# A change to a kernel

A Trainium2 kernel in Tile. Each change is traced through the code before it is run; then its result is given, and at the end why.

## The inputs

From the reference program:

~~~python
kernel_name = 'mk_adaln_ffn_d1_seqx_r2_f89b1b'
~~~

The reference program's inputs, by name, type and shape:

~~~text
x: float32 [8, 1024, 512]
cond_512: float32 [8, 256]
L0_cond_weight: float32 [512, 512]
L0_cond_bias: float32 [512]
L0_cond_affine_w: float32 [512, 256]
L0_cond_affine_b: float32 [512]
L0_ffn_router_w: float32 [64, 512]
L0_ffn_e_bias: float32 [64]
L0_ffn_gate_w: float32 [64, 512, 256]
L0_ffn_up_w: float32 [64, 512, 256]
L0_ffn_down_w: float32 [64, 256, 512]
L0_ffn_sh_gate_w: float32 [512, 1024]
L0_ffn_sh_up_w: float32 [512, 1024]
L0_ffn_sh_down_w: float32 [1024, 512]
~~~

## The kernel

This version passes the check below. Parts that the changes do not touch are left out, as marked.

~~~python
from contextlib import ExitStack
import numpy as np
import concourse.bacc as bacc
import concourse.bass as bass
import concourse.tile as tile
from concourse import mybir
from concourse._compat import with_exitstack
from concourse.bass_utils import run_bass_kernel_spmd
F32 = mybir.dt.float32
F32R = mybir.dt.float32r
I32 = mybir.dt.int32
AF = mybir.ActivationFunctionType
ALU = mybir.AluOpType
AX = mybir.AxisListType
ET = mybir.EngineType
PSUM = bass.MemoryType.PSUM
IOA = bass.IndirectOffsetOnAxis
P = 128
B, L, C = 8, 1024, 512
N = B * L
WD = 256
E, K, H, HS = 64, 8, 256, 1024
G, EPG, TG = 8, 8, 4
TT = 512
NT = N // TT
NB = N // P
KC = C // P
HC = HS // P
QT = 512
NH = E
NP = E
NF = 85
NU = NF + NH // 4 + NP // 2
TBITS = 4
GROUPS = [(b, 1 << b) for b in range(TBITS - 1, -1, -1)]
NX = (1 << TBITS) - 1
NSB = (NU + NX) * 4
NE = NH + NP + NF + NX
NTRASH = 4 * P
BIG = 1.0e30
C_ID, C_TRI, C_CUM, C_ONE, C_IOTA = 0, 128, 256, 320, 448
C_GRP = C_IOTA + NH + NP + NF
C_END = C_GRP + 8
def _consts():
    c = np.zeros((P, C_END), np.float32)
    c[:, C_ID:C_ID + P] = np.eye(P)
    c[:, C_TRI:C_TRI + P] = -np.tril(np.ones((P, P)), -1)
    c[:E, C_CUM:C_CUM + E] = np.triu(np.ones((E, E)))
    c[:, C_ONE:C_ONE + P] = 1.0
    c[:, C_IOTA:C_END] = np.concatenate([np.arange(NH), NH + 2 * np.arange(NP), NH + 2 * NP + 4 * np.arange(NF), 4 * np.arange(8)])[None, :]
    return c
@with_exitstack
def body(ctx, tc, xT, x, condT, wT, vecs, affT, rwT, ebias, wexp, shgu, shdn, cst, out):
    nc = tc.nc
    V, S, PE, GP, SP = nc.vector, nc.scalar, nc.tensor, nc.gpsimd, nc.sync
    def sub(o, a, b):
        V.tensor_tensor(o, a, b, ALU.subtract)
    def split(hi, lo, src):
        S.copy(hi, src)
        sub(lo, src, hi.bitcast(F32))
    y_d = nc.dram_tensor("y_d", [N + NTRASH, C], F32).ap()
    yT_d = nc.dram_tensor("yT_d", [NT, P, KC * TT], F32).ap()
    NR = N // P
    tab_d = nc.dram_tensor("tab_d", [E * NR + 4, 2 * P], F32).ap()
    places = tab_d.rearrange("r (s w) -> (r s) w", w=2)
    pp = ctx.enter_context(tc.tile_pool(name="pp", bufs=1, reuse_waits="tile"))
    cs = pp.tile([P, C_END], F32, name="cs")
    ident = cs[:, C_ID:C_ID + P]
    ones = cs[:, C_ONE:C_ONE + P]
    idr = pp.tile([P, P], F32R, name="idr")
    oner = pp.tile([P, P], F32R, name="oner")
    trir = pp.tile([P, P], F32R, name="trir")
    tokw = pp.tile([P, 2 * NSB], F32, name="tokw")
    slot_tok, slot_w = tokw[:, :NSB].bitcast(I32), tokw[:, NSB:]
    iexp = pp.tile([1, NE], I32, name="iexp")
    tbit = pp.tile([P, 8], I32, name="tbit")
    dctx = ExitStack()
    rctx, cctx = ExitStack(), ExitStack()
    FIRST = dict(xg=8, wg=2, wd=2, gh=1, gl=1, xh=1, xl=1)
    RX, ROC, RXG = 2, 6, 12
    sw = rctx.enter_context(tc.tile_pool(name="sw", bufs=1, side="right", reuse_waits="tile"))
    rp = rctx.enter_context(tc.tile_pool(name="rp", bufs=1, side="right", reuse_waits="tile"))
    yp = dctx.enter_context(tc.tile_pool(name="yp", bufs=6, reuse_waits="tile"))
    hp = dctx.enter_context(tc.tile_pool(name="hp", bufs=2, reuse_waits="tile"))
    psg = dctx.enter_context(tc.tile_pool(name="psg", bufs=3, space=PSUM, reuse_waits="tile"))
    score = rp.tile([P, NB, E], F32, name="score")
    mask = rp.tile([P, NB // 8, E, 8], F32R, name="mask")
    ebb = rp.tile([P, E], F32, name="ebb")
# ... lines 89 to 91 left out
    def gate_up(j, c):
        yh, yl = ys[j]
        pr = []
        for q in range(2):
            p_ = psg.tile([P, TT], F32, name="gu")
            n = 0
            for k in range(KC):
                for w_, y_ in ((guh[c], yh), (guh[c], yl), (gul[c], yh)):
                    PE.matmul(p_, lhsT=w_[:, q * KC + k], rhs=y_[k], start=n == 0, stop=n == 3 * KC - 1)
                    n += 1
            pr.append(p_)
        hb[j, c] = pr
    def hidden(j, c):
        pr = hb[j, c]
        h = hp.tile([P, TT], F32, name="h", bufs=1)
        hh = hp.tile([P, TT], F32R, name="hh")
        hl = hp.tile([P, TT], F32R, name="hl")
        S.activation(h, pr[0], AF.Silu)
        V.tensor_tensor(h, h, pr[1], ALU.mult)
        split(hh, hl, h)
        hb[j, c] = (hh, hl)
    gur = {}
    def fetch_gu(hc, stage, bufs):
        gur[hc] = stage.tile([P, 2 * KC, P], F32, name="gur", bufs=bufs)
        SP.dma_start(gur[hc], shgu[hc])
    def load_gu(hc):
        raw = gur.pop(hc)
        guh[hc] = sw_of(hc).tile([P, 2 * KC, P], F32R, name=f"guh{hc}")
        gul[hc] = sw_of(hc).tile([P, 2 * KC, P], F32R, name=f"gul{hc}")
        split(guh[hc], gul[hc], raw)
    pools = {}
    def sw_of(hc):
        return sw if hc < len(GUA) else pools["swb"]
    NBC = 8
    BURST = 8
    MA = 1
    GUA = (1, 2, 13)
    rank0 = rp.tile([P, NBC, G, G], F32, name="rank0")
    ebase = rp.tile([P, E], F32, name="ebase")
    erow = rp.tile([E, 1], F32, name="erow")
    block = rp.tile([P, P], F32, name="block")
    four = rp.tile([P, P], F32, name="four")
    four0 = rp.tile([P, 1], F32, name="four0")
    V.memset(rank0, 0.0)
    def route_mask(c):
        bs = slice(c * NBC, (c + 1) * NBC)
        sb = rp.tile([P, NBC, E], F32, name="sb")
        e1 = rp.tile([P, NBC, E], F32, name="e1")
        V.tensor_tensor(sb, score[:, bs], ebb.unsqueeze(1).to_broadcast([P, NBC, E]), ALU.add)
        s4 = sb.rearrange("p b (g j) -> p (b g) j", j=EPG)
        e4 = e1.rearrange("p b (g j) -> p (b g) j", j=EPG)
        NG = NBC * G
        m1 = rp.tile([P, NG], F32, name="m1")
        m2 = rp.tile([P, NG], F32, name="m2")
        cn = rp.tile([P, NG], F32, name="cn")
        V.tensor_reduce(m1, s4, axis=AX.X, op=ALU.max)
        yield 1.3
        V.tensor_tensor(e4, s4, m1.unsqueeze(2).to_broadcast([P, NG, EPG]), ALU.is_equal)
        V.tensor_reduce(cn, e4, axis=AX.X, op=ALU.add)
        yield 1.3
        V.scalar_tensor_tensor(e4, e4, -BIG, s4, ALU.mult, ALU.add)
        V.tensor_reduce(m2, e4, axis=AX.X, op=ALU.max)
        yield 1.3
        V.tensor_scalar(cn, cn, 1.5, -BIG, ALU.is_lt, ALU.mult)
        V.tensor_tensor(cn, cn, m1, ALU.add)
        V.tensor_tensor(m2, m2, cn, ALU.max)
        V.tensor_tensor(m1, m1, m2, ALU.add)
        gs = m1.rearrange("p (b g) -> p b g", g=G)
        for g in range(G):
            if g:
                V.tensor_tensor(rank0[:, :, g, :g], gs[:, :, :g], gs[:, :, g:g + 1].to_broadcast([P, NBC, g]), ALU.is_ge)
            if g < G - 1:
                V.tensor_tensor(rank0[:, :, g, g + 1:], gs[:, :, g + 1:], gs[:, :, g:g + 1].to_broadcast([P, NBC, G - 1 - g]), ALU.is_gt)
            if g == 3:
                yield 0.8
        yield 0.8
        V.tensor_reduce(cn, rank0.rearrange("p b g j -> p (b g) j"), axis=AX.X, op=ALU.add)
        V.tensor_scalar(cn, cn, TG - 0.5, -BIG, ALU.is_gt, ALU.mult)
        yield 1
        V.tensor_tensor(s4, s4, cn.unsqueeze(2).to_broadcast([P, NG, EPG]), ALU.add)
        yield 0.7
        v8 = rp.tile([P, NBC, 8], F32, name="v8")
        for b in range(NBC):
            V.max(v8[:, b], sb[:, b])
            V.match_replace(e1[:, b], v8[:, b], sb[:, b], -2.0 * BIG)
            if b == NBC // 2:
                yield 1.2
        yield 1.2
        V.tensor_scalar(mask[:, c].rearrange("p e b -> p b e"), e1, -1.5 * BIG, None, ALU.is_lt)
        yield 0.7
    with ExitStack() as actx:
        wa = actx.enter_context(tc.tile_pool(name="wa", bufs=1, reuse_waits="tile"))
        xa = actx.enter_context(tc.tile_pool(name="xa", bufs=2, reuse_waits="tile"))
        psa = actx.enter_context(tc.tile_pool(name="psa", bufs=1, space=PSUM, reuse_waits="tile"))
        xs, xhl, st = {}, {}, {}
        af = xa.tile([P, 2, C], F32, name="af", tag="yf")
        SP.dma_start(af, affT.rearrange("(k p) o -> p k o", p=P))
        cd = wa.tile([P, 2, B], F32, name="cd")
        S.dma_start(cd, condT.rearrange("(k p) b -> p k b", p=P))
        vc = wa.tile([P, 2, KC], F32, name="vc")
        S.dma_start(vc, vecs)
        wr = xa.tile([P, KC, C], F32, name="wr", tag="yf")
        wv = wT.rearrange("(k p) o -> k p o", p=P)
        def load_x(j):
            xs[j] = [xa.tile([P, TT], F32, name="xr", bufs=6) for _ in range(KC)]
            for k in range(KC):
                SP.dma_start(xs[j][k], xT[j, :, k * TT:(k + 1) * TT])
        xs[0] = [xa.tile([P, TT], F32, name="xr", bufs=6) for _ in range(KC)]
        for k in range(KC):
            SP.dma_start(wr[:, k], wv[k])
            S.dma_start(xs[0][k], xT[0, :, k * TT:(k + 1) * TT])
        rr = wa.tile([P, KC, E], F32, name="rr")
        SP.dma_start(rr, rwT.rearrange("(k p) e -> p k e", p=P))
        SP.dma_start(cs, cst)
        SP.dma_start(ebb, ebias.to_broadcast([P, E]))
        wh = wa.tile([P, KC, C], F32R, name="wh")
        wl = wa.tile([P, KC, C], F32R, name="wl")
        rhl = wa.tile([P, KC, 2, E], F32R, name="rhl")
        dc = wa.tile([P, KC, B], F32, name="dc")
        sty = wa.tile([P, KC, B], F32, name="sty")
        sty2 = wa.tile([P, KC, B], F32, name="sty2")
        w2 = xa.tile([P, KC, C], F32, name="w2", tag="yt")
        def styles():
            ps0 = [psa.tile([P, n, B], F32, name="ps0", tag="py", bufs=3) for n in (1, KC - 1)]
            for m in range(KC):
                for k in range(2):
                    PE.matmul(ps0[m > 0][:, max(m - 1, 0)], lhsT=af[:, k, m * P:(m + 1) * P], rhs=cd[:, k], start=k == 0, stop=k == 1)
            for k in range(KC):
                S.copy(wh[:, k], wr[:, k])
                if k < 2:
                    ks = slice(0, 1) if k == 0 else slice(1, KC)
                    n = ks.stop - ks.start
                    V.scalar_tensor_tensor(sty[:, ks], ps0[k], 1.0 / 16.0, vc[:, 1, ks].unsqueeze(2).to_broadcast([P, n, B]), ALU.mult, ALU.add)
                split_x(0, k)
                sub(wl[:, k], wr[:, k], wh[:, k].bitcast(F32))
                if k == 1:
                    V.tensor_tensor(sty2, sty, sty, ALU.mult)
                GP.tensor_tensor(w2[:, k], wr[:, k], wr[:, k], ALU.mult)
        def demodulation():
            ps1 = psa.tile([P, KC, B], F32, name="psm")
            for m in range(KC):
                for k in range(KC):
                    PE.matmul(ps1[:, m], lhsT=w2[:, k, m * P:(m + 1) * P], rhs=sty2[:, k], start=k == 0, stop=k == KC - 1)
            vv = wa.tile([P, KC, B], F32, name="vv")
            t0 = wa.tile([P, KC, B], F32, name="t0")
            V.tensor_scalar(vv, ps1, 1.0e-8, None, ALU.add)
            S.activation(t0, vv, AF.Sqrt)
            V.reciprocal(dc, t0)
            V.tensor_tensor(t0, dc, dc, ALU.mult)
            V.tensor_tensor(t0, t0, vv, ALU.mult)
            V.tensor_scalar(t0, t0, -0.5, 1.5, ALU.mult, ALU.add)
            V.tensor_tensor(dc, dc, t0, ALU.mult)
        z = xa.tile([P, C], F32, name="z", tag="yt")
        V.memset(z, 0.0)
        for r in range(NTRASH // P):
            SP.dma_start(y_d[N + r * P:N + (r + 1) * P], z)
            SP.dma_start(out[N + r * P:N + (r + 1) * P], z)
        def split_x(j, k):
            b = j * TT // L
            if k == 0:
                xhl[j] = ([], [])
            h = xa.tile([P, TT], F32R, name="xh", bufs=6)
            l = xa.tile([P, TT], F32R, name="xl", bufs=6)
            S.activation(h, xs[j][k], AF.Copy, scale=sty[:, k, b:b + 1])
            V.scalar_tensor_tensor(l, xs[j][k], sty[:, k, b:b + 1], h.bitcast(F32), ALU.mult, ALU.subtract)
            xhl[j][0].append(h)
            xhl[j][1].append(l)
        pys = {}
        def cond_to(j, m):
            if m == 0:
                st[j] = (xa.tile([P, KC, TT], F32, name="yf"), [], [])
            for l_, name in zip(st[j][1:], ("yh", "yl")):
                l_.append(yp.tile([P, TT], F32R, name=name))
            pys[j, m] = psg.tile([P, TT], F32, name="gu") if j == 0 and m == KC - 1 else psa.tile([P, TT], F32, name="py", bufs=3)
        def cond(j, m, k):
            hs, ls = xhl[j]
            for n, (w_, x_) in enumerate(((wh, hs), (wh, ls), (wl, hs))):
                PE.matmul(pys[j, m], lhsT=w_[:, k, m * P:(m + 1) * P], rhs=x_[k], start=k == 0 and n == 0, stop=k == KC - 1 and n == 2)
        def cond_out(j, m):
            b = j * TT // L
            yf, yh, yl = st[j]
            py = pys.pop((j, m))
            S.activation(yf[:, m], py, AF.Identity, bias=vc[:, 0, m:m + 1], scale=dc[:, m, b:b + 1])
            V.tensor_scalar(yf[:, m], yf[:, m], 256.0, -256.0, ALU.min, ALU.max)
            S.copy(yh[m], yf[:, m])
        def cond_lo(j, m):
            yf, yh, yl = st[j]
            sub(yl[m], yf[:, m], yh[m].bitcast(F32))
            rows(j, m)
            if j < NT - 1:
                SP.dma_start(yT_d[j, :, m * TT:(m + 1) * TT], yf[:, m])
        lts = {}
        def logits(j):
            yf, yh, yl = st[j]
            plt = psa.tile([P, TT], F32, name="plt")
            n = 0
            for k in range(KC):
                for y_ in (yh, yl):
                    PE.matmul(plt, lhsT=rhl[:, k].rearrange("p a e -> p (a e)"), rhs=y_[k], start=n == 0, stop=n == 2 * KC - 1)
                    n += 1
            lts[j] = xa.tile([P, TT], F32, name="lt")
            S.copy(lts[j], plt)
        yts = {}
        def rows(j, m):
            if m == 0:
                yts[j] = xa.tile([P, TT // 32, KC, 32], F32, name="yt")
            yt = yts[j]
            V.transpose(yt[:, :, m], st[j][0][:, m].rearrange("p (t a) -> p t a", a=32))
            if m == KC - 1:
                for q in range(4):
                    SP.dma_start(
                        y_d[j * TT:(j + 1) * TT, q * P:(q + 1) * P].rearrange("(t a) c -> a t c", a=32),
                        yt[32 * q:32 * q + 32].rearrange("p t m b -> p t (m b)"),
                    )
        def scores(j):
            plg = psa.tile([P, 4, 2, E], F32, name="psm")
            for s in range(4):
                PE.transpose(plg[:, s].rearrange("p a e -> p (a e)"), lts[j][:, s * P:(s + 1) * P], ident)
            lg = xa.tile([P, 4, E], F32, name="lg")
            S.copy(lg, plg[:, :, 0])
            V.tensor_tensor(lg, lg, plg[:, :, 1], ALU.add)
            S.activation(score[:, 4 * j:4 * j + 4], lg, AF.Sigmoid)
            scored[0] += 4
            del st[j]
            del lts[j]
        def early_masks():
            for c in range(MA):
                while scored[0] < (c + 1) * NBC:
                    yield
                for _ in route_mask(c):
                    yield
        scored = [0]
        mgen = early_masks()
        pat = tokw[:, :8 * P]
        pati = xa.tile([P, 4 * P], I32, name="pati", tag="lt")
        GP.iota(pati, pattern=[[1, 4 * P]], base=N, channel_multiplier=0)
        GP.memset(pat, 0.0)
        V.tensor_copy(pat.rearrange("p (s w) -> p w s", w=2)[:, 0], pati)
        def ramp(n, *args, **kw):
            t = xa.tile([P, N * K // P], I32, name="ramp", tag="lt")
            GP.iota(t[:, :n], *args, **kw)
            return t[:, :n]
        def constants():
            t = xa.tile([P, N * K // P], I32, name="ramp", tag="lt")
            GP.iota(t.rearrange("p (b k) -> p b k", k=K), pattern=[[P, NB], [0, K]], base=0, channel_multiplier=1)
            V.tensor_copy(tokw[:, :2 * N * K // P].rearrange("p (s w) -> p w s", w=2)[:, 0], t)
            V.tensor_copy(ebase, ramp(E, pattern=[[N, E]], base=0, channel_multiplier=0))
            V.tensor_copy(erow, ramp(1, pattern=[[0, 1]], base=-E * NR, channel_multiplier=NR)[:E])
            t = ramp(P, pattern=[[1, P]], base=0, channel_multiplier=0)
            V.tensor_copy(block, t)
            V.tensor_scalar(t, t, 3, None, ALU.bitwise_and)
            V.tensor_copy(four, t)
            t = ramp(1, pattern=[[0, 1]], base=0, channel_multiplier=1)
            V.tensor_scalar(t, t, 3, None, ALU.bitwise_and)
            V.tensor_scalar(four0, t, float(E * NR), None, ALU.add)
        def clear(r):
            SP.dma_start(
                tab_d[:E * NR].rearrange("(p r f) w -> p r (f w)", p=P, f=4)[:, 2 * r:2 * r + 2],
                pat.unsqueeze(1).to_broadcast([P, 2, 8 * P]),
            )
            if r == 0:
                SP.dma_start(tab_d[E * NR:].rearrange("(a r) w -> a (r w)", a=1), pat[0:1])
        with tc.manual_schedule(engines={ET.PE, ET.Activation, ET.DVE}):
            styles()
            load_x(1)
            for m in range(KC):
                cond_to(0, m)
            for k in range(KC):
                if k == KC - 1:
                    for q in range(KC):
                        split_x(1, q)
                    demodulation()
                for m in range(KC):
                    cond(0, m, k)
            for m in range(KC):
                cond_out(0, m)
                if m:
                    cond_lo(0, m - 1)
            V.tensor_copy(idr, ident)
            V.tensor_copy(oner, ones)
            V.tensor_copy(trir, cs[:, C_TRI:C_TRI + P])
            split(rhl[:, :, 0], rhl[:, :, 1], rr)
            for j in range(1, NT):
                more = j + 1 < NT
                if more:
                    load_x(j + 1)
                if j in GUA:
                    fetch_gu(GUA.index(j), xa, 1)
                if 3 <= j < 7:
                    clear(j - 3)
                if j == 9:
                    constants()
                for m in range(KC):
                    cond_to(j, m)
                    for k in range(KC):
                        cond(j, m, k)
                    for k in ((0,), (1,), (), (2, 3))[m] if more else ():
                        split_x(j + 1, k)
                    cond_out(j, m)
                    cond_lo(j - (m == 0), (m - 1) % KC)
                    if m == 1 and j >= 2:
                        scores(j - 2)
                    elif j >= 3 and m % 2 == 0:
                        next(mgen, None)
                logits(j - 1)
                if j in GUA:
                    load_gu(GUA.index(j))
            cond_lo(NT - 1, KC - 1)
            ys[NT - 1] = st[NT - 1][1:]
            gate_up(NT - 1, 0)
            scores(NT - 2)
            hidden(NT - 1, 0)
            logits(NT - 1)
            scores(NT - 1)
            for _ in mgen:
                pass
    wg, wd = [None] * 3, [None] * 3
    gh, gl, dh, dl, hh, hl = ([None] * 2 for _ in range(6))
    xh, xl = [None] * RX, [None] * RX
    hf, oc, xg = [None] * 3, [None] * ROC, [None] * RXG
    pt, po, pg = [None] * 2, [None] * 2, [None] * 4
    kinds = [
        (wg, [P, 2048], F32, "wg"), (wd, [P, 1024], F32, "wd"), (xg, [P, C], F32R, "xg"),
        (gh, [P, 2048], F32R, "gh"), (gl, [P, 2048], F32R, "gl"), (xh, [P, KC, QT], F32R, "xh"), (xl, [P, KC, QT], F32R, "xl"),
        (dh, [P, 1024], F32R, "dh"), (dl, [P, 1024], F32R, "dl"), (hh, [P, 2, QT], F32R, "hh"), (hl, [P, 2, QT], F32R, "hl"),
        (hf, [P, QT], F32, "hf"), (oc, [P, C], F32, "oc"),
    ]
    pkinds = [(pt, [P, KC, P], F32R, "pt"), (pg, [P, QT], F32, "pg"), (po, [P, C], F32, "po")]
    def allot(pool, kinds, most):
        for lst, shape, dt, name in kinds:
            for q in range(min(len(lst), most.get(name, len(lst)) if most else len(lst))):
                if lst[q] is None and (not most or name in most):
                    lst[q] = pool.tile(shape, dt, name=f"{name}{q}")
    class Unit:
        def __init__(self, unit, block, nb, i):
            self.unit, self.block, self.nb, self.i = unit, block, nb, i
            self.kind = {1: 0, 4: 1, 2: 2}[nb]
            self.q, self.xq, self.e = i % 2, i % RX, None
    held = {}
    line = [None]
    def queued(i_):
        i_ = getattr(i_, "ins", i_)
        if line[0] is not None:
            tc.add_manual_dep(i_, line[0].name, mybir.DependencyInfo(mybir.DependencyClass.NoSync, mybir.DependencyReason.DATA), reason="the order of GpSimd's transfers")
        line[0] = i_
        return i_
    def pt_of(g):
        return pt[g % 2 if pt[1] is not None else 0]
    def load(u, a):
        if u.e is None:
            u.e = SP.value_load(iexp[0:1, u.unit:u.unit + 1], min_val=0, max_val=E - 1)
        dst, lo, n = ((wg, 0, 2048), (wd, 2048, 1024))[a]
        src = wexp[bass.ds(u.e, 1), :, lo:lo + n].rearrange("a p f -> p (a f)")
        had = held.get((u.kind, a))
        held[u.kind, a] = u.e
        if had is None:
            SP.dma_start(dst[u.kind], src)
        else:
            SP.dma_start(dst[u.kind], src, cond=u.e != had)
    def gather(u, s, g):
        queued(GP.indirect_dma_start(xg[g % RXG].bitcast(F32), None, y_d, IOA(slot_tok[:, u.block + s:u.block + s + 1], 0)))
    def turn_x(u, s, g):
        for k in range(KC):
            PE.transpose(pt_of(g)[:, k], xg[g % RXG][:, k * P:(k + 1) * P], idr)
    def x_hi(u, s, g):
        S.copy(xh[u.xq][:, :, s * P:(s + 1) * P], pt_of(g).bitcast(F32))
    def x_lo(u, s, g):
        sl = slice(s * P, (s + 1) * P)
        sub(xl[u.xq][:, :, sl], pt_of(g).bitcast(F32), xh[u.xq][:, :, sl].bitcast(F32))
    def w_hi(u, c):
        a, sl = (gh, slice(c * 1024, (c + 1) * 1024)) if c < 2 else (dh, slice(0, 1024))
        S.copy(a[u.q][:, sl], (wg, wg, wd)[c][u.kind][:, sl])
    def w_lo(u, c):
        h_, l_, sl = (gh, gl, slice(c * 1024, (c + 1) * 1024)) if c < 2 else (dh, dl, slice(0, 1024))
        sub(l_[u.q][:, sl], (wg, wg, wd)[c][u.kind][:, sl], h_[u.q][:, sl].bitcast(F32))
    def part(u, o, m, out):
        n, w = 0, u.nb * P
        for k in range(KC):
            c = 1024 * o + k * H + m * P
            for w_, x_ in ((gh, xh), (gh, xl), (gl, xh)):
                PE.matmul(out, lhsT=w_[u.q][:, c:c + P], rhs=x_[u.xq][:, k, :w], start=n == 0, stop=n == 3 * KC - 1)
                n += 1
    def half(u, i, out):
        n = 0
        for k in (0, 1) if i == 0 else (2, 3):
            for x_, w_ in ((xh, gh), (xl, gh), (xh, gl)):
                wv = w_[u.q].rearrange("p (o k h) -> p k o h", o=2, k=KC)
                PE.matmul(out.rearrange("p (o h) -> p o h", o=2), lhsT=x_[u.xq][:, k, :P], rhs=wv[:, k], start=n == 0 and i == 0, stop=n == 5 and i == 1)
                n += 1
    def turn_h(u, f, b):
        for m in range(2):
            PE.transpose(pg[b % 4][:, m * P:(m + 1) * P], hf[f % 3][:, m * P:(m + 1) * P], ident)
    def down_c(u, s, d):
        n = 0
        for k in range(2):
            for h_, w_ in ((hh, dh), (hh, dl), (hl, dh)):
                PE.matmul(po[d % 2], lhsT=h_[u.q][:, k, s * P:(s + 1) * P], rhs=w_[u.q][:, k * C:(k + 1) * C], start=n == 0, stop=n == 5)
                n += 1
    def weigh(u, s, d):
        S.mul(oc[d % ROC], po[d % 2], slot_w[:, u.block + s:u.block + s + 1])
    def scatter(u, s, d):
        i_ = queued(GP.indirect_dma_start(out, IOA(slot_tok[:, u.block + s:u.block + s + 1], 0), oc[d % ROC], None, compute_op=ALU.add))
        u.sent = getattr(u, "sent", [])
        for p in u.sent:
            tc.declare_no_dep(i_, p, reason="a unit's rows differ")
        u.sent.append(i_)
    class Task:
        def __init__(self, eng, dur, lag, due, do, after):
            self.eng, self.dur, self.lag, self.due, self.do = eng, dur, lag, due, do
            self.after = [p for p in after if p is not None]
            self.left, self.then, self.ready, self.start = 0, [], 0.0, None
    DOWN = {1: (-8.5, 1.0), 2: (0.0, 4.2), 4: (3.4, 5.4)}
    TURN = {1: (9.9, 1.0), 2: (1.4, 3.4), 4: (16.6, 0.0)}
    def plan(units):
        tasks, T = [], {}
        def add(key, eng, dur, lag, due, do, *after):
            t = Task(eng, dur, lag, due, do, after)
            T[key] = t
            tasks.append(t)
            return t
        get = T.get
        ng = nb_ = nf_ = nd = 0
        bank, hfs, gts, dns = {}, {}, {}, {}
        last_of = {}
        at = 0.0
        gu_len = {1: 2 * 1.37, 2: 4 * 1.45, 4: 4 * 2.73}
        for n, u in enumerate(units):
            w = u.nb * P
            i, kind = u.i, u.kind
            lw = last_of.get(kind)
            last_of[kind] = i
            due = at
            for a in range(2):
                before = [T[lw, x, 2 if a else c] for x in ("wh", "wl") for c in ((0, 1) if a == 0 else (2,))] if lw is not None else []
                add((i, "load", a), "SP", 0.1, 12.0 if a == 0 else 8.0, due - 22 + 4 * a, lambda u=u, a=a: load(u, a), *before)
            for c in range(2):
                add((i, "wh", c), "ACT", 1.08, 0.15, due - 4.8 + 2.2 * c, lambda u=u, c=c: w_hi(u, c), T[i, "load", 0], get((i - 2, "gu")))
                add((i, "wl", c), "DVE", 1.22, 0.15, due - 3.7 + 2.2 * c, lambda u=u, c=c: w_lo(u, c), T[i, "wh", c], get((i - 2, "gu")))
            xlo = []
            for s in range(u.nb):
                g = ng
                ng += 1
                t0 = due - TURN[u.nb][0] - (u.nb - 1 - s) * TURN[u.nb][1]
                gts[g] = (i, "turn", s)
                add((i, "gather", s), "POOL", 1.3, 4.5, t0 - 9, lambda u=u, s=s, g=g: gather(u, s, g), get(gts.get(g - RXG)))
                add((i, "turn", s), "PE", 0.34, 0.45, t0, lambda u=u, s=s, g=g: turn_x(u, s, g), T[i, "gather", s], get(("xlo", g - 2)))
                add((i, "xh", s), "ACT", 0.62, 0.15, t0 + 0.6, lambda u=u, s=s, g=g: x_hi(u, s, g), T[i, "turn", s], get((i - RX, "gu")))
                xlo.append(add((i, "xl", s), "DVE", 0.69, 0.15, t0 + 1.3, lambda u=u, s=s, g=g: x_lo(u, s, g), T[i, "xh", s], get((i - RX, "gu"))))
                T["xlo", g] = xlo[-1]
            lo = []
            hq = [T[i - 2, "down", s] for s in range(units[n - 2].nb)] if n >= 2 else []
            def wait_bank(b):
                return [bank[b - 4]] if b >= 4 else []
            def wait_hf(f):
                return hfs.get(f - 3, [])
            if u.nb == 1:
                b, f = nb_, nf_
                nb_, nf_ = nb_ + 2, nf_ + 1
                g0 = add((i, "gu0"), "PE", 1.37, 0.1, due, lambda u=u, b=b: half(u, 0, pg[b % 4]), *xlo, T[i, "wl", 0], T[i, "wl", 1], *wait_bank(b))
                g1 = add((i, "gu"), "PE", 1.37, 0.5, due + 1.37, lambda u=u, b=b: half(u, 1, pg[b % 4]), g0)
                si = add((i, "si"), "ACT", 0.37, 0.15, due + 3.0, lambda b=b, f=f: S.activation(hf[f % 3][:, :256], pg[b % 4][:, :256], AF.Silu), g1, *wait_hf(f))
                mu = add((i, "mu"), "DVE", 0.40, 0.15, due + 3.4, lambda b=b, f=f: V.tensor_tensor(hf[f % 3][:, :256], hf[f % 3][:, :256], pg[b % 4][:, 256:], ALU.mult), si)
                bank[b] = mu
                th = add((i, "th"), "PE", 0.3, 0.5, due + 3.9, lambda u=u, f=f, b=b: turn_h(u, f, b + 1), mu, *wait_bank(b + 1))
                o_ = lambda a, u=u: a[u.q][:, :, :P]
                p_ = lambda b=b: pg[(b + 1) % 4][:, :256].rearrange("p (m s) -> p m s", m=2)
                h_ = add((i, "hh"), "ACT", 0.37, 0.15, due + 4.6, lambda o_=o_, p_=p_: S.copy(o_(hh), p_()), th, *hq)
                l_ = add((i, "hl"), "DVE", 0.40, 0.15, due + 5.0, lambda o_=o_, p_=p_: sub(o_(hl), p_(), o_(hh).bitcast(F32)), h_, *hq)
                bank[b + 1] = l_
                hfs[f] = [th]
                lo = [l_]
                ddue = due + 5.6
            elif u.nb == 2:
                b, f = nb_, nf_
                nb_, nf_ = nb_ + 2, nf_ + 1
                prev = []
                for o in range(2):
                    for m in range(2):
                        p = add((i, "gu") if o and m else (i, "gu", o, m), "PE", 1.45, 0.5, due + 1.45 * (2 * o + m),
                                lambda u=u, o=o, m=m, b=b: part(u, o, m, pg[(b + o) % 4][:, m * 256:(m + 1) * 256]),
                                *xlo, T[i, "wl", o], *(wait_bank(b + o) if m == 0 else []), *prev)
                        prev = [p]
                    if o == 0:
                        si = add((i, "si"), "ACT", 0.61, 0.15, due + 3.2, lambda b=b, f=f: S.activation(hf[f % 3], pg[b % 4], AF.Silu), p, *wait_hf(f))
                        bank[b] = si
                mu = add((i, "mu"), "DVE", 0.69, 0.15, due + 6.1, lambda b=b, f=f: V.tensor_tensor(hf[f % 3], hf[f % 3], pg[(b + 1) % 4], ALU.mult), si, p)
# ... lines 578 to 616 left out
            at += gu_len[u.nb] + u.nb * (0.34 + 1.37) + (0.3 if u.nb == 1 else 0)
        return tasks, T
    def arrange(tasks, done=()):
        for t in tasks:
# ... lines 621 to 627 left out
        def finish_(t, end):
            for x in t.then:
                x.left -= 1
                x.ready = max(x.ready, end)
                if x.left == 0 and x.start is None:
                    open_[x.eng].append(x)
# ... lines 634 to 659 left out
        assert all(t.start is not None for t in tasks)
        return order
    units, count = [], [0, 0, 0]
    want = (NH, NP, NF)
# ... lines 664 to 677 left out
    with ExitStack() as bctx:
        pools["swb"] = bctx.enter_context(tc.tile_pool(name="swb", bufs=1, reuse_waits="tile"))
        xb = bctx.enter_context(tc.tile_pool(name="xb", bufs=2, reuse_waits="tile"))
        psb = bctx.enter_context(tc.tile_pool(name="psb", bufs=1, space=PSUM, reuse_waits="tile"))
        sbt = rctx.enter_context(tc.tile_pool(name="sbt", bufs=1, side="right", reuse_waits="tile"))
        psr = rctx.enter_context(tc.tile_pool(name="psr", bufs=1, space=PSUM, side="right", reuse_waits="tile"))
        dnh, dnl = {}, {}
        def fetch_dn(hc):
            gur["d", hc] = xb.tile([P, C], F32, name="dnr", tag="gur")
            SP.dma_start(gur["d", hc], shdn[hc * P:(hc + 1) * P])
        def load_dn(hc):
            raw = gur.pop(("d", hc))
            dnh[hc] = pools["swb"].tile([P, C], F32R, name=f"dnh{hc}")
            dnl[hc] = pools["swb"].tile([P, C], F32R, name=f"dnl{hc}")
            split(dnh[hc], dnl[hc], raw)
        HOP = None
        def route_slots():
            ps = psr.tile([P, 512], F32, name="ps")
            twa = tokw[:, :2 * N * K // P].rearrange("p (c b k w) -> p c b k w", b=8, k=K, w=2)
            burst, landed = [], []
            upto = None
            for c in range(NB // NBC):
                if c >= MA:
                    yield from route_mask(c)
                so = sbt.tile([P, E, 8], F32R, name="so")
                d1 = sbt.tile([P, E, 8], F32, name="d1")
# ... lines 704 to 707 left out
                upto = sbt.tile([P, E], F32R, name="upto", bufs=2)
                V.tensor_copy(upto, so[:, :, 7].bitcast(F32))
                def over():
                    PE.matmul(ps, lhsT=oner, rhs=so.rearrange("p e b -> p (e b)"), start=True, stop=False)
                    PE.matmul(ps, lhsT=trir, rhs=mask[:, c].rearrange("p e b -> p (e b)"), start=False, stop=True)
                later.append(over)
                yield HOP
                sc = rp.tile([P, E, 8], F32, name="sc", tag="sb")
                V.tensor_tensor(sc, ps.rearrange("p (e b) -> p e b", b=8), ebase.unsqueeze(2).to_broadcast([P, E, 8]), ALU.add)
                V.tensor_tensor(sc, sc, mask[:, c].bitcast(F32), ALU.mult)
                yield 1.4
                mv = sc.rearrange("p e b -> p b e")
                p8 = sbt.tile([P, 8, 8], F32, name="p8")
# ... lines 721 to 723 left out
                w8 = sbt.tile([P, 8, 8], F32, name="w8")
                for k in range(K):
                    q = rp.tile([P, 8, E], F32, name="q", tag="e1")
# ... lines 727 to 730 left out
                ws = sbt.tile([P, 8], F32, name="ws")
# ... lines 732 to 736 left out
                ad = sbt.tile([P, 8, K], I32, name="ad", bufs=3)
                V.tensor_scalar(ad, p8, -1.0, None, ALU.add)
                yield 1.0
                for b in range(8):
                    for k in range(K):
                        i_ = GP.indirect_dma_start(places, IOA(ad[:, b, k:k + 1], 0), tw[:, b, k], None)
                        i_ = getattr(i_, "ins", i_)
                        if len(burst) == BURST:
                            landed[:], burst[:] = burst, []
                        for p in landed:
                            tc.add_manual_dep(i_, p.name, mybir.DependencyInfo(mybir.DependencyClass.Sync, mybir.DependencyReason.DATA), reason="bursts of writes")
# ... lines 748 to 753 left out
            ecnt = sbt.tile([E, 8], F32, name="ecnt")
            eci = sbt.tile([E, 4], I32, name="eci")
            ed = sbt.tile([E, E], F32, name="ed", tag="d1")
            V.tensor_tensor(ed, ps[:E, :E], ident[:E, :E], ALU.mult)
            V.tensor_reduce(ecnt[:, 0:1], ed, axis=AX.X, op=ALU.add)
            V.tensor_scalar(ecnt[:, 0:1], ecnt[:, 0:1], float(P - 1), None, ALU.add)
            V.tensor_copy(eci[:, 0:1], ecnt[:, 0:1])
            V.tensor_scalar(eci[:, 0:1], eci[:, 0:1], 7, None, ALU.logical_shift_right)
            V.tensor_scalar(eci[:, 1:2], eci[:, 0:1], 2, None, ALU.logical_shift_right)
            V.tensor_scalar(eci[:, 2:3], eci[:, 0:1], 1, 1, ALU.logical_shift_right, ALU.bitwise_and)
            V.tensor_scalar(eci[:, 3:4], eci[:, 0:1], 1, None, ALU.bitwise_and)
            V.tensor_copy(ecnt[:, 1:4], eci[:, 1:4])
            def cumulate():
                PE.matmul(ps[:E, 1:4], lhsT=cs[:E, C_CUM:C_CUM + E], rhs=ecnt[:, 1:4], start=True, stop=True)
                PE.matmul(ps[:, 4:7], lhsT=ones[:E], rhs=ecnt[:, 1:4], start=True, stop=True)
            later.append(cumulate)
            yield HOP
            ti = sbt.tile([P, 8], I32, name="ti")
            tf = sbt.tile([P, 4], F32, name="tf")
            tb = sbt.tile([P, 8], I32, name="tb")
            gp = sbt.tile([P, 8], F32, name="gp")
# ... lines 775 to 779 left out
            V.tensor_copy(tf[:, 1:2], ti[:, 3:4])
            V.tensor_scalar(ti[:, 4:5], ps[:, 4:5], tf[:, 1:2], float(-NU), ALU.add, ALU.add)
            V.tensor_scalar(ti[:, 5:6], ti[:, 4:5], 0, None, ALU.max)
            yield 1.8
            V.tensor_scalar(tbit[:, TBITS:TBITS + 1], ti[:, 5:6], 1, None, ALU.min)
            for b in range(TBITS - 1, -1, -1):
                V.tensor_scalar(tbit[:, b:b + 1], ti[:, 5:6], b, 1, ALU.logical_shift_right, ALU.bitwise_and)
                V.tensor_scalar(tb[:, b:b + 1], ti[:, 5:6], b + 1, b + 1, ALU.logical_shift_right, ALU.logical_shift_left)
            yield 1.5
# ... lines 789 to 792 left out
            g2 = sbt.tile([E, 8], F32, name="g2")
            ex = sbt.tile([E, NX], F32, name="ex")
# ... lines 795 to 800 left out
            ic = sbt.tile([E, NE], F32, name="ic", tag="so")
# ... lines 802 to 808 left out
            ie = sbt.tile([1, 2, NE], F32, name="ie", tag="d1")
            V.tensor_scalar(ie[:, 0], ps[:1, 192:192 + NE], E - 0.5, -float(E), ALU.is_gt, ALU.mult)
            V.tensor_tensor(ie[:, 1], ie[:, 0], ps[:1, 192:192 + NE], ALU.add)
            V.tensor_scalar(ie[:, 0], ie[:, 1], E - 0.5, -float(E), ALU.is_gt, ALU.mult)
            V.tensor_tensor(ie[:, 1], ie[:, 0], ie[:, 1], ALU.add)
            V.tensor_scalar(iexp, ie[:, 1], float(E - 1), None, ALU.min)
            yield HOP
            lim = sbt.tile([E, 3, 3], F32, name="lim")
            size, ends = (4.0, 2.0, 1.0), (4, 5, 6)
            for r in range(3):
                V.tensor_copy(lim[:, r, 1:2], ecnt[:, ends[r]:ends[r] + 1])
                V.scalar_tensor_tensor(lim[:, r, 0:1], ecnt[:, 1 + r:2 + r], -size[r], ecnt[:, ends[r]:ends[r] + 1], ALU.mult, ALU.add)
                if r == 0:
                    V.tensor_tensor(lim[:, r, 2:3], erow, lim[:, r, 0:1], ALU.subtract)
                else:
                    V.scalar_tensor_tensor(erow, ecnt[:, r:r + 1], size[r - 1], erow, ALU.mult, ALU.add)
                    V.tensor_tensor(lim[:, r, 2:3], erow, lim[:, r, 0:1], ALU.subtract)
            yield 2.0
            for g in range(0, NSB, P):
                n = min(P, NSB - g)
                bk = sbt.tile([E, 2, P], F32, name="bk")
                V.tensor_scalar(bk[:, 0], block[:E], float(g), None, ALU.add)
                m0 = 4 * NU - g
                if m0 < n:
                    V.tensor_copy(bk[:, 0, m0:n].rearrange("e (u f) -> e u f", f=4), ex.unsqueeze(2).to_broadcast([E, NX, 4]))
                    V.tensor_tensor(bk[:, 0, m0:n], bk[:, 0, m0:n], four[:E, m0:n], ALU.add)
                V.tensor_tensor(bk[:, 1], bk[:, 0], four[:E], ALU.subtract)
                inn = sbt.tile([E, 3, P], F32, name="inn", tag="so")
                for r in range(3):
# ... lines 838 to 840 left out
                def row(inn=inn, n=n, g=g // P):
                    for r in range(3):
                        PE.matmul(ps[:n, g:g + 1], lhsT=inn[:, r, :n], rhs=ones[:E, 0:1], start=r == 0, stop=r == 2)
                later.append(row)
                yield HOP
            NG = (NSB + P - 1) // P
            rows_ = sbt.tile([P, NG], I32, name="rows_")
            V.tensor_scalar(rows_[:, :NG - 1], ps[:, :NG - 1], four0, None, ALU.add)
            n = NSB - (NG - 1) * P
            V.tensor_scalar(rows_[:n, NG - 1:], ps[:n, NG - 1:NG], four0[:n], None, ALU.add)
            tg = []
            for pool, t in ((rp, "sb"), (rp, "e1"), (sbt, "d1")):
                two = pool.tile([P, 2, 2 * P], F32, name="tg", tag=t)
                tg += [two[:, 0], two[:, 1]]
            for g in range(NG):
                n = min(P, NSB - g * P)
                GP.indirect_dma_start(tg[g][:n], None, tab_d, IOA(rows_[:n, g:g + 1], 0))
            while len(holding):
                yield HOP
# ... lines 860 to 863 left out
                    def turn(gs_=gs_, w=w, a=a):
                        for g in gs_:
                            n = min(P, NSB - g * P)
                            PE.transpose(ps[:, (g - a) * P:(g - a) * P + n], tg[g][:n].rearrange("b (s w) -> b w s", w=2)[:, w], ident[:n, :n])
# ... lines 868 to 871 left out
        rst = sbt.tile([P, E * 8], F32, name="rst")
# ... lines 873 to 877 left out
        def fetch_y(j, k):
            gur["y", j, k] = xb.tile([P, TT], F32, name="yr", tag="gur")
            SP.dma_start(gur["y", j, k], yT_d[j, :, k * TT:(k + 1) * TT])
        def load_y(j, k):
            yh, yl = ys.setdefault(j, ([], []))
            yh.append(yp.tile([P, TT], F32R, name="yh"))
            yl.append(yp.tile([P, TT], F32R, name="yl"))
            split(yh[k], yl[k], gur.pop(("y", j, k)))
        acc = {}
        def down(j, c):
            hh, hl = hb.pop((j, c))
            if c == 0:
                acc[j] = [psb.tile([P, C], F32, name=f"po{s}") for s in range(4)]
            for s in range(4):
                ts = slice(s * P, (s + 1) * P)
                for n, (h_, w_) in enumerate(((hh, dnh), (hh, dnl), (hl, dnh))):
                    PE.matmul(acc[j][s], lhsT=h_[:, ts], rhs=w_[c], start=c == 0 and n == 0, stop=c == HC - 1 and n == 2)
        begun = []
        def early(*key):
            byname[key].do()
            begun.append(byname[key])
        def early_x(s):
            for q in ("turn", "xh", "xl"):
                early(0, q, s)
        xn = {}
        def fetch_res(j):
            for s in range(4):
                r = j * TT + s * P
                xn[s] = xb.tile([P, C], F32, name="xn", bufs=4)
                SP.dma_start(xn[s], x[r:r + P])
        def finish(j):
            for s in range(4):
                r = j * TT + s * P
                V.tensor_tensor(xn[s], xn[s], acc[j][s], ALU.add)
                SP.dma_start(out[r:r + P], xn[s])
            del acc[j]
        with tc.manual_schedule(engines={ET.PE, ET.SP, ET.Activation, ET.DVE}):
# ... lines 915 to 918 left out
            def fetch(f, g, *a):
                f(*a)
                todo.append((g, a))
            fetch(fetch_dn, load_dn, 0)
            for i, (j, c) in enumerate(steps):
# ... lines 924 to 938 left out
                if i == len(steps) - 4:
                    assert next(rgen, True) is True
                    rctx.close()
                    c0 = cctx.enter_context(tc.tile_pool(name="c0", bufs=1, side="right", reuse_waits="tile"))
                    psc0 = cctx.enter_context(tc.tile_pool(name="psc0", bufs=1, space=PSUM, side="right", reuse_waits="tile"))
# ... lines 944 to 984 left out
    with cctx:
        allot(cctx.enter_context(tc.tile_pool(name="cp", bufs=1, reuse_waits="tile")), kinds, None)
        allot(cctx.enter_context(tc.tile_pool(name="psc", bufs=1, space=PSUM, reuse_waits="tile")), pkinds, None)
# ... lines 988 to 997 left out
_SHAPES = dict(
# ... lines 999 to 1001 left out
def _layout(i):
# ... lines 1003 to 1019 left out
    a["cst"] = _consts()
    return {k: np.ascontiguousarray(v) for k, v in a.items()}
def kernel(**inputs):
    arrays = _layout(inputs)
    nc = bacc.Bacc("TRN2", target_bir_lowering=False, num_devices=1)
    args = []
    for name, shape in _SHAPES.items():
        assert arrays[name].shape == shape, (name, arrays[name].shape)
        args.append(nc.dram_tensor(f"in_{name}", shape, F32, kind="ExternalInput").ap())
    out = nc.dram_tensor("out_0", (N + NTRASH, C), F32, kind="ExternalOutput").ap()
    with tile.TileContext(nc) as tc:
        body(tc, *args, out)
    r = run_bass_kernel_spmd(nc, [{f"in_{k}": v for k, v in arrays.items()}], core_ids=[0])
    return r.results[0]["out_0"][:N].reshape(B, L, C)
~~~

## The check

Each version is built for the chip and then run in the instruction-level simulator with its race detector on. The run must end, and the outputs must be finite and agree with the reference within bounds. A version can fail by a data race, a semaphore race, a deadlock, NaN or inf, wrong values, a read of memory that it has not written, or a refusal by the build. The simulator fills memory that was never written with NaN and refuses most reads of bytes that still belong to an earlier tile. Tile gives a tile its slot at its first write; tiles of one tag take their slots in the order in which the code first writes them, while other ready work may be reordered; a deadlock over slots is found when the kernel is built.

## Change 1, to the kernel above

~~~diff
--- before.py
+++ after.py
@@ -322,28 +322,24 @@
                     yield
         scored = [0]
         mgen = early_masks()
-        pat = tokw[:, :8 * P]
-        pati = xa.tile([P, 4 * P], I32, name="pati", tag="lt")
-        GP.iota(pati, pattern=[[1, 4 * P]], base=N, channel_multiplier=0)
+        pat = tokw[:, :2 * N * K // P]
+        tok = pat.rearrange("p (s w) -> p w s", w=2)[:, 0]
         GP.memset(pat, 0.0)
-        V.tensor_copy(pat.rearrange("p (s w) -> p w s", w=2)[:, 0], pati)
-        def ramp(n, *args, **kw):
-            t = xa.tile([P, N * K // P], I32, name="ramp", tag="lt")
-            GP.iota(t[:, :n], *args, **kw)
-            return t[:, :n]
+        GP.iota(tok.bitcast(I32), pattern=[[1, N * K // P]], base=N, channel_multiplier=0)
+        V.tensor_copy(tok, tok.bitcast(I32))
+        ini = wa.tile([P, 256], I32, name="ini")
+        GP.iota(ini[:, :P], pattern=[[1, P]], base=0, channel_multiplier=0)
+        GP.iota(ini[:, P:P + E], pattern=[[N, E]], base=0, channel_multiplier=0)
+        GP.iota(ini[:, 200:201], pattern=[[0, 1]], base=-E * NR, channel_multiplier=NR)
+        GP.iota(ini[:, 201:202], pattern=[[0, 1]], base=0, channel_multiplier=1)
         def constants():
-            t = xa.tile([P, N * K // P], I32, name="ramp", tag="lt")
-            GP.iota(t.rearrange("p (b k) -> p b k", k=K), pattern=[[P, NB], [0, K]], base=0, channel_multiplier=1)
-            V.tensor_copy(tokw[:, :2 * N * K // P].rearrange("p (s w) -> p w s", w=2)[:, 0], t)
-            V.tensor_copy(ebase, ramp(E, pattern=[[N, E]], base=0, channel_multiplier=0))
-            V.tensor_copy(erow, ramp(1, pattern=[[0, 1]], base=-E * NR, channel_multiplier=NR)[:E])
-            t = ramp(P, pattern=[[1, P]], base=0, channel_multiplier=0)
-            V.tensor_copy(block, t)
-            V.tensor_scalar(t, t, 3, None, ALU.bitwise_and)
-            V.tensor_copy(four, t)
-            t = ramp(1, pattern=[[0, 1]], base=0, channel_multiplier=1)
-            V.tensor_scalar(t, t, 3, None, ALU.bitwise_and)
-            V.tensor_scalar(four0, t, float(E * NR), None, ALU.add)
+            V.tensor_copy(tok, tok.bitcast(I32))
+            V.tensor_copy(ebase, ini[:, P:P + E])
+            V.tensor_copy(erow, ini[:E, 200:201])
+            V.tensor_copy(block, ini[:, :P])
+            V.tensor_scalar(ini, ini, 3, None, ALU.bitwise_and)
+            V.tensor_copy(four, ini[:, :P])
+            V.tensor_scalar(four0, ini[:, 201:202], float(E * NR), None, ALU.add)
         def clear(r):
             SP.dma_start(
                 tab_d[:E * NR].rearrange("(p r f) w -> p r (f w)", p=P, f=4)[:, 2 * r:2 * r + 2],
@@ -379,7 +375,9 @@
                     fetch_gu(GUA.index(j), xa, 1)
                 if 3 <= j < 7:
                     clear(j - 3)
-                if j == 9:
+                if j == 8:
+                    GP.iota(tok.bitcast(I32).rearrange("p (b k) -> p b k", k=K), pattern=[[P, NB], [0, K]], base=0, channel_multiplier=1)
+                if j == 10:
                     constants()
                 for m in range(KC):
                     cond_to(j, m)
~~~

### Trace

1. The diff, hunk by hunk.
- Hunk 1a: `pat` becomes `tokw[:, :2 * N * K // P]`. `pati` and `ramp` (tag `lt` in `xa`) go. `tok` is the even columns of `pat`, filled in place by `GP.iota` as int32 and then cast in place by `V.tensor_copy`.
- Hunk 1b: a new tile `ini` [128, 256] I32 in `wa`, written by four `GP.iota` calls.
- Hunk 1c: `constants()` reads from `ini`, masks `ini` in one `bitwise_and`, and casts `tok` in place.
- Hunk 2: the token iota is issued at `j == 8` into `tok`, and `constants()` moves from `j == 9` to `j == 10`.
- No PSUM bank is touched and no semaphore is written by hand.

2. Shapes. N = 8192, K = 8, P = 128, so `2 * N * K // P` = 1024 = `8 * P`, and `pat` keeps its width. NU = 85 + 16 + 32 = 133, NX = 15, NSB = 592, so `tokw` has 1184 columns and `pat` fits. `tok` is [128, 512] with a step of 2 elements; the iota count `N * K // P` = 512 equals the old `4 * P`. In `clear`, `pat.unsqueeze(1).to_broadcast([P, 2, 8 * P])` still matches 1024 columns.

3. First fill of `pat`. `GP.memset(pat, 0.0)` writes all 1024 columns. The iota then writes int32 8192 to 8703 into columns 0, 2, ..., 1022. Can the memset land after the iota? Both are GpSimd writes to the same partitions of tile `tokw`. The Trainium skill, "GPSIMD Engine Reference", warns that consecutive Pool instructions are no barrier between cores, but the warning concerns partitions written by a different core. Here each core writes its own 16 partitions both times, and the overlap on `tokw` is a dependency that Tile tracks. Odd columns stay 0.0.

4. The in-place cast `V.tensor_copy(tok, tok.bitcast(I32))`. Source and destination are the same bytes with the same pattern, 4-byte elements on both sides. The Trainium skill, "VectorE: DVE Perf Modes", warns of outputs that partially overlap the input in two-port mode. With an exact overlap each port writes only the element it has itself read, so that hazard does not arise. Values up to 8703 lie below 2^24 and convert exactly. Whether the builder accepts an iota with a stepped output is not settled by the printed lines; the Trainium skill does not say. That stays a possible refusal.

5. The second fill against `clear`. `clear(j - 3)` runs at j = 3, 4, 5, 6 as r = 0, 1, 2, 3, each DMA reading `pat` (r = 0 also reads `pat[0:1]`). Rows: E * NR = 4096 = 128 x 8 x 4, and `2 * r:2 * r + 2` covers 0 to 8. The iota at j = 8 overwrites `tok`. Could it overtake a `clear` DMA still reading? The DMAs are traced earlier as plain reads of `tokw`, so the iota carries a write-after-read wait on them. GpSimd is outside `engines={ET.PE, ET.Activation, ET.DVE}` and may be reordered, but only within its dependencies. The old code had the VectorE write at j = 9 carry that wait; it passes to the iota.

6. Values of the second fill. The pattern `[[P, NB], [0, K]]` with `channel_multiplier=1` gives 128b + p for b = 0 to 63, repeated 8 times: 0 at b = 0, p = 0; 4096 + p at b = 32; 8191 at the end. At j = 10 the cast turns these into floats once. Between j = 8 and j = 10 `tok` holds raw integers; no printed line reads `pat` then, since the last `clear` is at j = 6. The first cast ran on the first fill and the second on the second fill, so nothing is converted twice.

7. Who writes `ini`. It is a fresh tile of 256 columns, 1024 bytes per partition.
- `ini[:, :P]`: columns 0 to 127.
- `ini[:, P:P + E]`: columns 128 to 191.
- `ini[:, 200:201]`: column 200.
- `ini[:, 201:202]`: column 201.
That is 128 + 64 + 1 + 1 = 194 columns. Columns 192 to 199 (8) and 202 to 255 (54) have no writer, 62 in all. No memset or DMA names `ini`.

8. Who reads `ini`, in the order of `constants()` on VectorE.
- `ebase` from columns 128 to 191: written, values 8192e up to 516096, exact.
- `erow` from `ini[:E, 200:201]`: written, -4096 + 64p, as before.
- `block` from columns 0 to 127: written.
- `V.tensor_scalar(ini, ini, 3, None, ALU.bitwise_and)`: the input is the whole tile, columns 0 to 255.
Does this read bytes that nothing wrote under the name `ini`? In the old code the masked `t` was `t[:, :n]`, the slice that `ramp` had just filled with n = 128 and n = 1. The new line has no slice. It reads columns 192 to 199 and 202 to 255 on all 128 partitions, which by step 7 have no writer. `constants()` is called unconditionally at j = 10, inside `range(1, NT)` with NT = 16, so the read happens on every schedule.

9. Would those bytes turn up as NaN instead? The operand is int32 under a bitwise operation; a NaN pattern masked with 3 is an integer from 0 to 3. The later reads are `ini[:, :P]` into `four` and `ini[:, 201:202]` into `four0`, both from written columns, giving i & 3 and (p & 3) + 4096 as in the old code. The unwritten columns feed nothing further, so the outputs would not show the fault; the fault is the read itself, which the check lists as a failure.

10. Order within `constants()`. The mask destroys columns 128 to 191 and 200, but `ebase`, `erow` and `block` are copied before it, and Tile orders the mask after those reads of `ini`. `four` and `four0` read after the mask. The values are right.

11. Removed `lt` tiles. `pati` and five `ramp` tiles leave the tag, which now holds only `lts[j]` [128, 512] F32, 2048 bytes, the same slot size as before. With two slots, `logits(j - 1)` at the end of trip j writes `lts[j - 1]`, and `scores(j - 2)` at m = 1 of trip j has already read `lts[j - 2]`. Fewer claimants add no slot cycle, and the waits that go only guarded the ramp contents.

12. Consumers of the constants. `ebase`, `erow`, `block`, `four`, `four0` and `twa` are read in `route_slots`, traced after the `actx` block; `route_mask(0)` under `early_masks` uses none of them. Moving to j = 10 is harmless on the printed lines. Parts of `route_slots` are left out and are not assumed.

13. Space. `wa` grows by 1024 bytes per partition while `xa` keeps its slots. The total cannot be formed, as lines 89 to 91 and others are left out; an overflow is possible but not shown.

14. Weighing. A build refusal, for the stepped iota or the extra 1 KiB, would come first but is only possible, and no printed line shows it. The `pat` accesses are ordered through `tokw`. The whole-tile `bitwise_and` at j = 10 reads 62 unwritten columns of `ini` on every schedule. The forecast is a failure by a read of memory that was never written, at that instruction.

Verdict before the run: it reads memory that it has not written, or goes out of bounds (chance of passing: 10 in 100).

### Result

The version read memory that it had not written, or went out of bounds.

~~~text
RuntimeError: Attempt to read data for sbuf tensor ini_142 (id: 39) accessed memory that's partially uninitialized
~~~

## Trying a fix

Step 8 found this fault: the tensor `ini_142` in the message is the tile `ini`, and the whole-tile `bitwise_and` reads its 62 columns without a writer. A repair has to mask only written columns: `ini[:, :P]` for `four` and `ini[:, 201:202]` for `four0`.

~~~diff
--- before.py
+++ after.py
@@ -338,5 +338,6 @@
             V.tensor_copy(erow, ini[:E, 200:201])
             V.tensor_copy(block, ini[:, :P])
-            V.tensor_scalar(ini, ini, 3, None, ALU.bitwise_and)
+            V.tensor_scalar(ini[:, :P], ini[:, :P], 3, None, ALU.bitwise_and)
+            V.tensor_scalar(ini[:, 201:202], ini[:, 201:202], 3, None, ALU.bitwise_and)
             V.tensor_copy(four, ini[:, :P])
             V.tensor_scalar(four0, ini[:, 201:202], float(E * NR), None, ALU.add)
~~~

Both masks now read exactly the columns that the first and the fourth `GP.iota` into `ini` wrote, and `four` and `four0` receive the same values as in the passing version. The space for `ini` and the stepped iota got through the build, since the run reached a read. The patch adds one small VectorE instruction. What remains is a second fault hidden behind this one, such as an ordering problem on `tok`; the printed accesses show none. Chance of passing: 88 in 100.

The patched version passed the check.

The pass confirms that the two sliced masks remove the read, and that the casts of `tok` in their first places and the iota at `j == 8` hold in the simulator; the patched version was not run on a chip. This is a cure, and it gives up only the single mask instruction. That a repair has to narrow the mask to those two slices is too strong: filling all of `ini` before its iotas would also serve, since every masked column would then be written.

## Why change 1 failed

The rule is the check's: a VectorE read of bytes that nothing wrote fails, whatever becomes of the result. Before the change `ramp` protected these lines, because it returned `t[:, :n]`, exactly the slice that its iota had filled.

By the code only the checker objects: the masked garbage lands in the tile's own unused columns, and later reads take written columns alone (on a chip: not run).

The trace in hindsight. Steps 7 and 8 decided it, and both hold. Step 5 rested on how Tile tracks the DMA reads of `tokw`, step 4 left the builder's handling of a stepped iota open, and steps 12 and 13 stopped at left-out lines. The runs settle two doubts: the stepped iota into `tok.bitcast(I32)` was accepted, and the extra 1024 bytes per partition in `wa` fit. The patched version keeps the iota at `j == 8`, the first cast where the change put it and the second in `constants()` at `j == 10`; it ran to the end, and the simulator found no race there. The trace named no second fault, and none showed.

To carry over. When a tile is filled slice by slice, list the columns each fill writes and compare them with every later operand, above all one that names the tile without a slice.
